# A change to a kernel

A Trainium2 kernel in raw Bass. Each change is traced through the code before it is run; then its result is given, and at the end why.

## The inputs

From the reference program:

~~~python
kernel_name = 'mk_cond_seq_d2_seqx_r4_4821d2'
~~~

The reference program's inputs, by name, type and shape:

~~~text
x: float32 [8, 512, 256]
cond_256: float32 [8, 64]
L0_cond_norm_w: float32 [256, 64]
L0_cond_up_w: float32 [2048, 256]
L0_cond_down_w: float32 [256, 1024]
L1_cond_attn_gamma_w: float32 [256, 64]
L1_cond_attn_beta_w: float32 [256, 64]
L1_cond_W_q: float32 [256, 256]
L1_cond_W_k: float32 [256, 256]
L1_cond_W_v: float32 [256, 256]
L1_cond_W_o: float32 [256, 256]
L1_cond_attn_alpha_w: float32 [256, 64]
L1_cond_ffn_gamma_w: float32 [256, 64]
L1_cond_ffn_beta_w: float32 [256, 64]
L1_cond_gate_w: float32 [1024, 256]
L1_cond_hidden_w: float32 [1024, 256]
L1_cond_out_w: float32 [256, 1024]
L1_cond_out_b: float32 [256]
L1_cond_ffn_alpha_w: float32 [256, 64]
~~~

## The kernel

This version passes the check below. Parts that the changes do not touch are left out, as marked.

~~~python
import concourse.bass as bass
from concourse import mybir
from contextlib import ExitStack
def cond_seq_kernel(nc, x_tok, xT, condT, norm_wT, up_wT, down_wT, agam_wT, abet_wT, wqT, wkT, wvT, woT,
                    aalpha_wT, fgam_wT, fbet_wT, gate_wT, hidden_wT, out_wT, out_b, falpha_wT, out):
    f32 = mybir.dt.float32
    f32r = mybir.dt.float32r
    bf16 = mybir.dt.bfloat16
    ALU = mybir.AluOpType
    ACT = mybir.ActivationFunctionType
    AX = mybir.AxisListType
    P = 128
    B = condT.shape[1]
    C = condT.shape[0]
    D = norm_wT.shape[1]
    KD = D // P
    S = xT.shape[0] * P // B
    T = S // P
    FF = down_wT.shape[0]
    KF = FF // P
    NH = gate_wT.shape[1] // P
    HD = 16
    G = 4
    J = 4
    W = 512
    EPS = 1e-6
    ROUND = 1.5 * 2.0 ** 23
    QMAX = 127.0
    PARTS = ((0, 0), (0, 1), (1, 0))
    ROWS = 3 * HD
    SROWS = ROWS + 2
    ctx = ExitStack()
    with ctx:
        def sb(stack, name, shape, dt=f32):
            return stack.enter_context(nc.sbuf_tensor(name, shape, dt))
        def sem(name):
            return ctx.enter_context(nc.semaphore(name))
        def dram(name, shape):
            return nc.dram_tensor(name, shape, f32, kind="Internal").ap()
# ... lines 40 to 42 left out
        psum = [ctx.enter_context(nc.psum_tensor(f"bank{i}", [P, W], f32)) for i in range(8)]
# ... lines 44 to 121 left out
                   qT_copied: 1, down_done: 1, x1_done: 4, ms_done: 1, rstd_done: 2, ms2_done: 1,
                   rstd2_done: 1, xn_transposed: 1, xa_done: 1,
                   x1_stored[0]: 1, x1_stored[1]: 1, x1_stored[2]: 1, x1_stored[3]: 1,
                   xa_stored[0]: 1, xa_stored[1]: 1}
        vext_zeroed = sem("vext_zeroed")
        ones_ready = sem("ones_ready")
        xa_loaded = sem("xa_loaded")
        x1_loaded = [sem(f"x1_loaded{m}") for m in range(2)]
        aalpha_loaded = sem("aalpha_loaded")
        falpha_loaded = sem("falpha_loaded")
        pair_full = [sem("bank_a_full"), sem("bank_b_full")]
        pair_free = [sem("bank_a_free"), sem("bank_b_free")]
        q_in_high = sem("q_in_high")
        q_in_low = sem("q_in_low")
        f_in_high = sem("f_in_high")
        f_in_low = sem("f_in_low")
        qkv_projected = sem("qkv_projected")
        qk_high = sem("qk_high")
        stacked = [sem(f"stacked{m}") for m in range(2)]
        raw_full = sem("raw_full")
        raw_read = sem("raw_read")
        shift_high = sem("shift_high")
        shift_loaded = sem("shift_loaded")
        score_full = sem("score_full")
        exp_done = sem("exp_done")
        pv_done = sem("pv_done")
        o_read = sem("o_read")
        norm_steps = sem("norm_steps")
        on_done = sem("on_done")
        on_high = sem("on_high")
        on_low = sem("on_low")
        wo_done = sem("wo_done")
        x2_done = [sem(f"x2_done{m}") for m in range(2)]
        square3_done = sem("square3_done")
        ms3_done = sem("ms3_done")
        rstd3_done = sem("rstd3_done")
        xn3_done = sem("xn3_done")
        x2_biased = sem("x2_biased")
        tanh_done = sem("tanh_done")
        prod_high = sem("prod_high")
        prod_low = sem("prod_low")
        ffn_projected = sem("ffn_projected")
        product_done = sem("product_done")
        y_done = sem("y_done")
        y_stored = [sem(f"y_stored{m}") for m in range(2)]
        CREDIT2 = {pair_free[0]: 1, pair_free[1]: 1, raw_read: 2, exp_done: 1, pv_done: 2, o_read: 1, on_low: 1,
                   shift_loaded: 1, ffn_projected: 2, wo_done: 1, prod_low: 1, q_in_low: 1, f_in_low: 2,
                   x2_done[0]: 1, x2_done[1]: 1, y_done: 2, y_stored[0]: 1, y_stored[1]: 1}
        def credited(s, value):
            return value + CREDIT1.get(s, CREDIT2.get(s, 0))
        def live(tile, lag):
            return tile is None or 0 <= tile - lag < B * T
        with nc.Block() as block:
            @block.sync
            def _(sp):
                sp.dma_start(up_st[:], up_wT.rearrange("(k p) n -> p k n", p=P)).then_inc(weight_loaded[0], 16)
                sp.dma_start(down_st[:], down_wT.rearrange("(k p) n -> p k n", p=P)).then_inc(down_loaded, 16)
                for n in (1, 2, 3, 5, 6, 7):
                    dst, _, src = pairs[n]
                    sp.dma_start(dst[:], src.rearrange("(k p) n -> p k n", p=P)).then_inc(weight_loaded[n], 16)
                sp.wait_ge(ostage_zeroed, 1)
                wo_rows = woT.rearrange("(g j d) n -> j d g n", g=G, j=J)
                for j in range(J):
                    sp.dma_start(o_st[32 * j:32 * j + HD, :, :], wo_rows[j]).then_inc(weight_loaded[4], 16)
                sp.wait_ge(alpha_done, 3)
                sp.dma_start(alpha_dram, alpha_sb[:].rearrange("b a n -> b (a n)")).then_inc(alpha_stored, 16)
                sp.wait_ge(alpha_stored, 16)
            @block.scalar
            def _(act):
                act.dma_start(cond_sb[:], condT).then_inc(small_loaded, 16)
                for n, w in enumerate((norm_wT, agam_wT, abet_wT, fgam_wT, fbet_wT, aalpha_wT, falpha_wT)):
                    act.dma_start(vec_w[:, n, :], w).then_inc(small_loaded, 16)
                act.dma_start(outb_sb[:], out_b.partition_broadcast(B)).then_inc(small_loaded, 16)
                for n, (src, dst, _) in enumerate(pairs):
                    act.wait_ge(weight_loaded[n], 64 if n == 4 else 16)
                    nc.scalar.activation(dst[0][:], src[:], ACT.Copy).then_inc(high_done, 1)
            @block.gpsimd
            def _(pool):
                for s, value in list(CREDIT1.items()) + list(CREDIT2.items()):
                    nc.gpsimd.sem_inc(s, value)
                nc.gpsimd.memset(o_st[:], 0.0).then_inc(ostage_zeroed, 1)
                nc.gpsimd.memset(minus_half[:], -0.5)
                nc.gpsimd.memset(ones[:], 1.0).then_inc(consts_ready, 1)
                nc.gpsimd.memset(ident[:], 0.0).then_inc(consts_ready, 1)
                nc.gpsimd.memset(identb[:], 0.0).then_inc(consts_ready, 1)
                pool.wait_ge(consts_ready, 3)
                for m in (ident, identb):
                    nc.gpsimd.affine_select(out=m[:], in_=m[:], compare_op=ALU.not_equal, fill=1.0, base=0,
                                            pattern=[[-1, P]], channel_multiplier=1).then_inc(consts_ready, 1)
            @block.tensor
            def _(pe):
                pe.wait_ge(small_loaded, 16 * 9)
                for v in range(5):
                    for k in range(KD):
                        last = nc.tensor.matmul(psum[0][:, (v * KD + k) * B:(v * KD + k + 1) * B],
                                                vec_w[:, v, k * P:(k + 1) * P], cond_sb[:], start=True, stop=True)
                last.then_inc(vectors_done, 1)
                for v in range(2):
                    last = nc.tensor.matmul(psum[1][0:B, v * D:(v + 1) * D], cond_sb[:], vec_w[:, 5 + v, :],
                                            start=True, stop=True)
                last.then_inc(vectors_done, 1)
                pe.wait_ge(consts_ready, 5)
                pe.wait_ge(down_steps, 1)
                nc.tensor.matmul(psum[2][:, 0:1], ones[:], absum[:], start=True, stop=True).then_inc(mean_summed, 1)
            @block.vector
            def _(dve):
                dve.wait_ge(vectors_done, 1)
                vectors = psum[0][:, 0:5 * KD * B].rearrange("p (v b) -> p b v", b=B)
                nc.vector.tensor_scalar(par[:, :, 0:KD], vectors[:, :, 0:KD], 1.0, None, ALU.add)
                nc.vector.tensor_copy(par[:, :, KD:], vectors[:, :, KD:])
                dve.wait_ge(vectors_done, 2)
# ... lines 233 to 244 left out
                dve.wait_ge(down_steps, 2)
                nc.vector.tensor_scalar(wdeq[:], mean[:], 1.0 / QMAX, None, ALU.mult)
                nc.vector.reciprocal(wscale[:], mean[:]).then_inc(down_steps, 1)
                dve.wait_ge(down_steps, 3)
# ... lines 249 to 253 left out
                dve.wait_ge(down_steps, 5)
                nc.vector.tensor_scalar(down_q[:], down_st[:], ROUND, None, ALU.subtract)
                for n, (src, dst, _) in enumerate(pairs):
                    dve.wait_ge(high_done, n + 1)
# ... lines 258 to 287 left out
        UP, DOWN, NORM, STORE = 1, 2, 3, 4
        def back(b, t, lag):
            return b + (t - lag) // T, (t - lag) % T, b * T + (t - lag)
        def load_tile(sp, b, t, tile):
            if live(tile, 0):
                b, t, n = back(b, t, 0)
                sp.wait_ge(x1_done, credited(x1_done, n - 3))
                sp.dma_start(xt[:, t, :], x_tok[b, t * P:(t + 1) * P, :]).then_inc(xt_loaded[t], 16)
                sp.wait_ge(x_scaled, credited(x_scaled, n - 1))
                sp.dma_start(xk[:, t % 2, :, :], xT[n, :, :, :]).then_inc(xk_loaded[t % 2], 16)
# ... lines 298 to 322 left out
            def act_gelu(j):
                b, t, n = back(b0, t0, UP)
                act.wait_ge(up_gate_done, 2 * n + j + 1)
                act.wait_ge(rstd_done, credited(rstd_done, n + 1))
                act.wait_ge(h_done, credited(h_done, 2 * n + j - 1))
                nc.scalar.activation(gelu[:, j, :], gate_bank[j][:], ACT.Gelu, scale=rstd[:, t % 2:t % 2 + 1]) \
                    .then_inc(gelu_done, 1)
# ... lines 330 to 356 left out
        def pe_tile(pe, b0, t0, tile):
            def up(j):
                b, t, n = back(b0, t0, UP)
                for bank, col, free, full in ((gate_bank[j], FF + j * W, gelu_done, up_gate_done),
                                              (val_bank[j], j * W, h_done, up_val_done)):
                    pe.wait_ge(free, credited(free, 2 * n + j - 1))
                    steps = [(a, m, k) for k in range(KD) for a, m in PARTS]
                    for i, (a, m, k) in enumerate(steps):
                        last = nc.tensor.matmul(bank[:], xs_part[a][:, t % 2, k, :], up_w[m][:, k, col:col + W],
                                                start=(i == 0), stop=(i == len(steps) - 1))
                    last.then_inc(full, 1)
# ... lines 368 to 370 left out
            if live(tile, DOWN):
# ... lines 372 to 374 left out
                for k in range(KF):
                    last = nc.tensor.transpose(tr_bank[:, k * P:(k + 1) * P], h_q[:, t % 2, k * P:(k + 1) * P],
                                               identb[:])
                last.then_inc(q_transposed, 1)
            if live(tile, UP):
                up(1)
                nc.tensor.nop().then_inc(up_done, 1)
            if live(tile, DOWN):
                b, t, m = back(b0, t0, DOWN)
                pe.wait_ge(qT_copied, credited(qT_copied, m + 1))
                pe.wait_ge(x1_done, credited(x1_done, m))
                for k in range(KF):
                    last = nc.tensor.matmul(down_bank[:, 0:D], qT[:, k * P:(k + 1) * P], down_q[:, k, :],
                                            start=(k == 0), stop=(k == KF - 1))
                last.then_inc(down_done, 1)
            if live(tile, NORM):
# ... lines 391 to 393 left out
                for k in range(KD):
                    last = nc.tensor.transpose(xn_bank[:, k * P:(k + 1) * P], xn[:, k * P:(k + 1) * P], ident[:])
                last.then_inc(xn_transposed, 1)
        def dve_tile(dve, b0, t0, tile):
            if live(tile, 0):
                b, t, n = back(b0, t0, 0)
                if t == 0:
                    dve.wait_ge(x_scaled, credited(x_scaled, n))
                    nc.vector.tensor_scalar(cur_scale[:], par[:, b, SCALE0:SCALE0 + KD], 1.0, None, ALU.mult) \
                        .then_inc(scale_ready, 1)
                dve.wait_ge(x_scaled, credited(x_scaled, n + 1))
# ... lines 405 to 414 left out
            def gate(j):
                b, t, n = back(b0, t0, UP)
                dve.wait_ge(up_val_done, 2 * n + j + 1)
                dve.wait_ge(gelu_done, credited(gelu_done, 2 * n + j + 1))
                nc.vector.scalar_tensor_tensor(h[:, j * W:(j + 1) * W], val_bank[j][:],
                                               rstd[:, t % 2:t % 2 + 1], gelu[:, j, :], ALU.mult, ALU.mult) \
                    .then_inc(h_done, 1)
            if live(tile, UP):
                gate(0)
            if live(tile, NORM):
                b, t, m = back(b0, t0, NORM)
                dve.wait_ge(rstd2_done, credited(rstd2_done, m + 1))
                dve.wait_ge(xn_transposed, credited(xn_transposed, m))
                nc.vector.tensor_scalar(xn[:], x1t[:, t, :], rstd2[:], None, ALU.mult).then_inc(xn_done, 1)
            if live(tile, UP):
                b, t, n = back(b0, t0, UP)
# ... lines 431 to 434 left out
                dve.wait_ge(scale_steps, 4 * n + 1)
                nc.vector.tensor_scalar(amax[:, 1:2], amax[:, 0:1], 1e-5, None, ALU.max).then_inc(scale_steps, 1)
                dve.wait_ge(scale_steps, 4 * n + 2)
                nc.vector.reciprocal(amax[:, 2:3], amax[:, 1:2]).then_inc(scale_steps, 1)
                nc.vector.tensor_tensor(dequant[:, t % 2:t % 2 + 1], amax[:, 1:2], wdeq[:], ALU.mult) \
                    .then_inc(dequant_done, 1)
                dve.wait_ge(scale_steps, 4 * n + 3)
                nc.vector.tensor_scalar(amax[:, 3:4], amax[:, 2:3], QMAX, None, ALU.mult).then_inc(scale_steps, 1)
                dve.wait_ge(scale_steps, 4 * n + 4)
                nc.vector.tensor_scalar(h_rounded[:], h[:], amax[:, 3:4], ROUND, ALU.mult, ALU.add) \
# ... lines 445 to 449 left out
            if live(tile, DOWN):
                b, t, m = back(b0, t0, DOWN)
                dve.wait_ge(down_done, credited(down_done, m + 1))
                dve.wait_ge(dequant_done, m + 1)
                if tile is None or m >= T:
                    dve.wait_ge(x1_stored[t], credited(x1_stored[t], b * 16))
                nc.vector.scalar_tensor_tensor(x1t[:, t, :], down_bank[:, 0:D], dequant[:, t % 2:t % 2 + 1],
                                               xt[:, t, :], ALU.mult, ALU.add).then_inc(x1_done, 1)
            if live(tile, NORM):
                b, t, m = back(b0, t0, NORM)
                dve.wait_ge(xn_transposed, credited(xn_transposed, m + 1))
                if tile is None or m >= 2:
                    dve.wait_ge(xa_stored[t % 2], credited(xa_stored[t % 2], (b * 2 + t // 2) * 16))
                for k in range(KD):
# ... lines 464 to 467 left out
        def phase1_program(eng, tile_step):
            for t in range(T):
                tile_step(eng, 0, t, t)
            with eng.Fori(1, B) as b:
                for t in range(T):
                    tile_step(eng, b, t, None)
            for t in range(STORE):
                tile_step(eng, B, t, B * T + t)
        with nc.Block() as block:
            @block.sync
            def _(sp):
                phase1_program(sp, load_tile)
            @block.scalar
            def _(act):
                phase1_program(act, act_tile)
                for t in range(T):
                    act.wait_ge(x1_stored[t], credited(x1_stored[t], B * 16))
                for s in range(2):
                    act.wait_ge(xa_stored[s], credited(xa_stored[s], B * T // 2 * 16))
            @block.gpsimd
            def _(pool):
                phase1_program(pool, pool_tile)
            @block.tensor
            def _(pe):
                phase1_program(pe, pe_tile)
            @block.vector
            def _(dve):
                phase1_program(dve, dve_tile)
        phase1.close()
        q_stack = sb(ctx, "q_stack", [P, 2 * G, S], f32r)
# ... lines 498 to 521 left out
        ab = psum[6:8]
        SOFTMAX_SCALE = HD ** -0.5
        HALF = T // 2
        RAW = J * T + 1
        STACK = 12 * 16
        RESERVED = NH - 2
        def staging(m, w):
            if m == 0:
                return split[:, 2 + w, :], split[:, 6 + w, :]
            return hid[0][:, RESERVED + w, :], hid[1][:, RESERVED + w, :]
        def xa_split_act(act, c, first=False):
            act.wait_ge(xa_loaded, (c + 1) * 16)
            if not first:
                act.wait_ge(qkv_projected, c)
            nc.scalar.activation(xa_part[0][:].rearrange("p k (t n) -> p t k n", t=T), x_in[:], ACT.Copy) \
                .then_inc(q_in_high, 1)
        def xa_split_pool(pool, c):
            pool.wait_ge(q_in_high, c + 1)
            nc.gpsimd.tensor_tensor(xa_part[1][:].rearrange("p k (t n) -> p t k n", t=T), x_in[:],
                                    xa_part[0][:].rearrange("p k (t n) -> p t k n", t=T).bitcast(f32),
                                    ALU.subtract).then_inc(q_in_low, 1)
        PROJECTION = [(a, m, k) for k in range(KD) for a, m in PARTS]
        def qk_pe(pe, c, m, w, use, h):
            if h == 0:
                pe.wait_ge(q_in_low, credited(q_in_low, c + 1))
                pe.wait_ge(pair_free[w], credited(pair_free[w], use))
            weight = (wq, wk)[w]
            for i in (range(3) if h == 0 else range(3, 6)):
                a, wp, k = PROJECTION[i]
                last = nc.tensor.matmul(ab[w][:], weight[wp][:, k, m * P:(m + 1) * P], xa_part[a][:, k, :],
                                        start=(i == 0), stop=(i == 5))
            if h == 1:
                last.then_inc(pair_full[w], 1)
        def qk_act(act, m, w, use):
            act.wait_ge(pair_full[w], use + 1)
            nc.scalar.activation(staging(m, w)[0], ab[w][:], ACT.Copy, scale=SOFTMAX_SCALE if w == 0 else 1.0) \
                .then_inc(qk_high, 1)
        def qk_dve(dve, m, w, n):
            dve.wait_ge(qk_high, n + w + 1)
            high, low = staging(m, w)
            nc.vector.scalar_tensor_tensor(low, ab[w][:], SOFTMAX_SCALE if w == 0 else 1.0, high.bitcast(f32),
                                           ALU.mult, ALU.subtract).then_inc(pair_free[w], 1)
        def stack_sp(sp, m, use):
            for w, stack, parts in ((0, q_stack, (0, 0, 1)), (1, k_stack, (0, 1, 0))):
                sp.wait_ge(pair_free[w], credited(pair_free[w], use + 1))
                for half in range(2):
                    for r, part in enumerate(parts):
                        sp.dma_start(stack[64 * half + HD * r:64 * half + HD * (r + 1), G * m:G * m + G, :].bitcast(f32),
                                     staging(m, w)[part][64 * half:64 * half + 64, :].bitcast(f32)) \
                            .then_inc(stacked[m], 16)
        def v_pe(pe, c, m, use, h):
            if h == 0:
                pe.wait_ge(q_in_low, credited(q_in_low, c + 1))
                pe.wait_ge(pair_free[m], credited(pair_free[m], use))
            tok = (m * HALF + h) * P
            for i, (a, wp, k) in enumerate(PROJECTION):
                last = nc.tensor.matmul(ab[m][:, h * D:(h + 1) * D], xa_part[a][:, k, tok:tok + P],
                                        wv[wp][:, k, :], start=(i == 0), stop=(i == 5))
            if h == 1:
                last.then_inc(pair_full[m], 1)
        def v_dve(dve, c, m, use):
            dve.wait_ge(pv_done, credited(pv_done, c * 16))
            dve.wait_ge(pair_full[m], use + 1)
            nc.vector.tensor_scalar(v_ext[:, m * HALF:(m + 1) * HALF, :, 0:HD],
                                    ab[m][:].rearrange("p (t h d) -> p t h d", t=HALF, d=HD), 1.0, None, ALU.mult) \
                .then_inc(pair_free[m], 1)
        def raw_score(pe, b, g, s):
            j, qt = s // T, s % T
            half, slot = j % 2, 2 * g + j // 2
            idx = RAW * g + s
            if s == 0 and g % 2 == 0:
                pe.wait_ge(stacked[g // 2], (b + 1) * STACK)
            pe.wait_ge(raw_read, credited(raw_read, b * (RAW * G) + (idx - 1)))
            rows = slice(64 * half, 64 * half + ROWS)
            nc.tensor.matmul(raw_bank[idx % 2][:], q_stack[rows, slot, qt * P:(qt + 1) * P], k_stack[rows, slot, :],
                             start=True, stop=True).then_inc(raw_full, 1)
        def maxima_transposed(pe, b, g):
            idx = RAW * g + J * T
            pe.wait_ge(raw_read, credited(raw_read, b * (RAW * G) + idx))
            nc.tensor.transpose(raw_bank[idx % 2][0:J * T, 0:P], rowmax[:], ident[:]).then_inc(raw_full, 1)
        def maximum_dve(dve, b, g, s):
            j, qt = s // T, s % T
            idx = RAW * g + s
            col = (j % 2) * 8 + (j // 2) * T + qt
            dve.wait_ge(raw_full, b * (RAW * G) + (idx + 1))
            nc.vector.reduce_max(rowmax[:, col:col + 1], raw_bank[idx % 2][:], AX.X).then_inc(raw_read, 1)
        def shift_dve(dve, b, g):
            idx = RAW * g + J * T
            dve.wait_ge(raw_full, b * (RAW * G) + (idx + 1))
            dve.wait_ge(shift_loaded, credited(shift_loaded, (b * G + g) * 64))
            src = raw_bank[idx % 2][0:J * T, 0:P]
            nc.vector.tensor_scalar(shift[0][:], src, -1.0, None, ALU.mult).then_inc(shift_high, 1)
            dve.wait_ge(shift_high, b * G + (g + 1))
            nc.vector.scalar_tensor_tensor(shift[1][:], src, -1.0, shift[0][:].bitcast(f32), ALU.mult,
                                           ALU.subtract).then_inc(raw_read, 1)
        def shift_sp(sp, b, g):
            sp.wait_ge(raw_read, credited(raw_read, b * (RAW * G) + RAW * (g + 1)))
            for half in range(2):
                for part in range(2):
                    row = 64 * half + ROWS + part
                    sp.dma_start(q_stack[row:row + 1, 2 * g:2 * g + 2, :].bitcast(f32),
                                 shift[part][8 * half:8 * half + 8, :].bitcast(f32)).then_inc(shift_loaded, 16)
        def score_pe(pe, b, g, kt, j):
            half, slot = j % 2, 2 * g + j // 2
            c = 16 * g + J * kt + j
            pe.wait_ge(exp_done, credited(exp_done, b * 64 + (c - 2 if c >= 3 else 0)))
            rows = slice(64 * half, 64 * half + SROWS)
            nc.tensor.matmul(score_bank[c % 3][:], k_stack[rows, slot, kt * P:(kt + 1) * P], q_stack[rows, slot, :],
                             start=True, stop=True).then_inc(score_full, 1)
        def exp_act(act, b, g, kt, j):
            if j == 0:
                act.wait_ge(pv_done, credited(pv_done, b * 16 + (4 * g + kt - 1)))
            c = 16 * g + J * kt + j
            act.wait_ge(score_full, b * 64 + (c + 1))
            nc.scalar.activation(probs[:, (kt % 2) * J + j, :], score_bank[c % 3][:], ACT.Exp).then_inc(exp_done, 1)
        def values_pe(pe, b, g, kt, u=None):
            if u is not None:
                for m in range(2):
                    pe.wait_ge(pair_free[m], credited(pair_free[m], u + 1))
            pe.wait_ge(exp_done, credited(exp_done, b * 64 + (16 * g + J * (kt + 1))))
            if kt == 0:
                pe.wait_ge(o_read, credited(o_read, b * G + g))
            for j in range(J):
                last = nc.tensor.matmul(o_bank[32 * j:32 * j + HD + 1, :], v_ext[:, kt, J * g + j, :],
                                        probs[:, (kt % 2) * J + j, :], start=(kt == 0), stop=(kt == T - 1))
            last.then_inc(pv_done, 1)
        def normalise_dve(dve, b, g):
            dve.wait_ge(pv_done, credited(pv_done, b * 16 + 4 * (g + 1)))
            nc.vector.transpose(o_tok[:], o_bank[:]).then_inc(o_read, 1)
            blocks = o_tok[:].rearrange("p (q d) -> p q d", d=32)
            dve.wait_ge(o_read, credited(o_read, b * G + (g + 1)))
            nc.vector.reciprocal(inv_sum[:], blocks[:, :, HD:HD + 1]).then_inc(norm_steps, 1)
            dve.wait_ge(norm_steps, b * (2 * G) + (2 * g + 1))
            nc.vector.tensor_tensor(blocks, blocks, inv_sum[:].broadcast_to([P, S // 32, 32]), ALU.mult) \
                .then_inc(norm_steps, 1)
            dve.wait_ge(norm_steps, b * (2 * G) + (2 * g + 2))
            dve.wait_ge(on_low, credited(on_low, b * G + g))
            nc.vector.transpose(o_sb[:], o_tok[:]).then_inc(on_done, 1)
        def normalise_act(act, b, g, staged):
            act.wait_ge(on_done, b * G + (g + 1))
            if g == 0:
                act.wait_ge(wo_done, credited(wo_done, b))
            if g == 2:
                act.wait_ge(stacked[0], staged * STACK)
            nc.scalar.activation(split[:, g, :], o_sb[:], ACT.Copy).then_inc(on_high, 1)
        def normalise_pool(pool, b, g):
            pool.wait_ge(on_high, b * G + (g + 1))
            nc.gpsimd.tensor_tensor(split[:, 4 + g, :], o_sb[:], split[:, g, :].bitcast(f32), ALU.subtract) \
                .then_inc(on_low, 1)
        def bank_view(m):
            return ab[m][:].rearrange("p (t n) -> p t n", t=HALF)
        def halves(tile, m):
            return tile[:, m * HALF:(m + 1) * HALF, :]
        def by_tiles(tile):
            return tile[:].rearrange("p (t n) -> p t n", t=HALF)
        def wo_pe(pe, c, t, use, h):
            m = t // HALF
            if h == 0 and t == 0:
                pe.wait_ge(on_low, credited(on_low, c * G + G))
            if h == 0 and t % HALF == 0:
                pe.wait_ge(pair_free[m], credited(pair_free[m], use))
            steps = [(a, wp, g) for g in range(G) for a, wp in PARTS]
            for i in (range(6) if h == 0 else range(6, 12)):
                a, wp, g = steps[i]
                last = nc.tensor.matmul(ab[m][:, (t % HALF) * D:(t % HALF + 1) * D],
                                        split[:, 4 * a + g, t * P:(t + 1) * P], wo[wp][:, g, :],
                                        start=(i == 0), stop=(i == len(steps) - 1))
            if h == 1 and t % HALF == HALF - 1:
                last.then_inc(pair_full[m], 1)
            if h == 1 and t == T - 1:
                nc.tensor.nop().then_inc(wo_done, 1)
        def wo_dve(dve, c, m, use):
            dve.wait_ge(aalpha_loaded, (c + 1) * 16)
            dve.wait_ge(pair_full[m], use + 1)
            dve.wait_ge(y_done, credited(y_done, 2 * c))
            nc.vector.tensor_tensor(by_tiles(scratch[m]), bank_view(m),
                                    aalpha[:].unsqueeze(1).broadcast_to([P, HALF, D]), ALU.mult) \
                .then_inc(pair_free[m], 1)
            dve.wait_ge(x1_loaded[m], (c + 1) * 16)
            dve.wait_ge(pair_free[m], credited(pair_free[m], use + 1))
            nc.vector.tensor_tensor(halves(x2, m), halves(x2, m), by_tiles(scratch[m]), ALU.add) \
                .then_inc(x2_done[m], 1)
        def squares_act(act, c):
            for t in range(T):
                m = t // HALF
                act.wait_ge(x2_done[m], credited(x2_done[m], c + 1))
                last = nc.scalar.activation(scratch[m][:, (t % HALF) * D:(t % HALF + 1) * D], x2[:, t, :], ACT.Square,
                                            accum_out=ss3[:, t:t + 1])
            last.then_inc(square3_done, 1)
        def mean_dve(dve, c):
            dve.wait_ge(square3_done, c + 1)
            nc.vector.tensor_scalar(ms3[:], ss3[:], 1.0 / D, EPS, ALU.mult, ALU.add).then_inc(ms3_done, 1)
        def rstd_pool(pool, c):
            pool.wait_ge(ms3_done, c + 1)
            nc.gpsimd.tensor_tensor(rstd3[:], ms3[:], minus_half[:], ALU.pow).then_inc(rstd3_done, 1)
        def normed_dve(dve, c, splits):
            dve.wait_ge(rstd3_done, c + 1)
            dve.wait_ge(q_in_low, credited(q_in_low, splits))
            for t in range(T):
                last = nc.vector.tensor_scalar(xn3[:, t, :], x2[:, t, :], rstd3[:, t:t + 1], None, ALU.mult)
            last.then_inc(xn3_done, 1)
        def bias_pool(pool, c):
            pool.wait_ge(falpha_loaded, (c + 1) * 16)
            pool.wait_ge(xn3_done, c + 1)
            nc.gpsimd.tensor_tensor(x2[:], x2[:], falpha[:, 1:2, :].broadcast_to([P, T, D]), ALU.add) \
                .then_inc(x2_biased, 1)
        def xf_pe(pe, c, use):
            pe.wait_ge(xn3_done, c + 1)
            for k in range(KD):
                pe.wait_ge(pair_free[k], credited(pair_free[k], use))
                for t in range(T):
                    last = nc.tensor.transpose(ab[k][:, t * P:(t + 1) * P], xn3[:, t, k * P:(k + 1) * P], ident[:])
                last.then_inc(pair_full[k], 1)
        def xf_dve(dve, c, use):
            for k in range(KD):
                dve.wait_ge(pair_full[k], use + 1)
            for k in range(KD):
                nc.vector.tensor_scalar(x_in[:, :, k, :], ab[k][:].rearrange("p (t n) -> p t n", t=T),
                                        par[:, c, FGAM + k:FGAM + k + 1], par[:, c, FBET + k:FBET + k + 1],
                                        ALU.mult, ALU.add).then_inc(pair_free[k], 1)
        def xf_act(act, c, use):
            act.wait_ge(ffn_projected, credited(ffn_projected, c))
            for k in range(KD):
                act.wait_ge(pair_free[k], credited(pair_free[k], use + 1))
                nc.scalar.activation(xf_part[0][:, k, :].rearrange("p (t n) -> p t n", t=T), x_in[:, :, k, :],
                                     ACT.Copy).then_inc(f_in_high, 1)
        def xf_pool(pool, c):
            for k in range(KD):
                pool.wait_ge(f_in_high, KD * c + (k + 1))
                nc.gpsimd.tensor_tensor(xf_part[1][:, k, :].rearrange("p (t n) -> p t n", t=T), x_in[:, :, k, :],
                                        xf_part[0][:, k, :].rearrange("p (t n) -> p t n", t=T).bitcast(f32),
                                        ALU.subtract).then_inc(f_in_low, 1)
        def hidden_pe(pe, c, n, f, use, h):
            if h == 0:
                pe.wait_ge(f_in_low, credited(f_in_low, KD * (c + 1)))
                pe.wait_ge(pair_free[n], credited(pair_free[n], use + f))
            weight = (gate_w, hidden_w)[n]
            for i in (range(3) if h == 0 else range(3, 6)):
                a, wp, k = PROJECTION[i]
                last = nc.tensor.matmul(ab[n][:], weight[wp][:, k, f * P:(f + 1) * P], xf_part[a][:, k, :],
                                        start=(i == 0), stop=(i == 5))
            if h == 1:
                last.then_inc(pair_full[n], 1)
                if n == 1 and f == NH - 1:
                    nc.tensor.nop().then_inc(ffn_projected, 1)
        def gate_act(act, c, f, use):
            act.wait_ge(pair_full[0], use + (f + 1))
            if f > 0:
                act.wait_ge(pair_free[1], credited(pair_free[1], use + f))
            nc.scalar.activation(scratch[0][:], ab[0][:], ACT.Tanh, scale=0.5).then_inc(tanh_done, 1)
        def gate_dve(dve, c, f):
            dve.wait_ge(tanh_done, c * NH + (f + 1))
            nc.vector.scalar_tensor_tensor(scratch[0][:], scratch[0][:], 1.0, ab[0][:], ALU.add, ALU.mult) \
                .then_inc(pair_free[0], 1)
        def product_dve(dve, c, f, use):
            dve.wait_ge(pair_free[0], credited(pair_free[0], use + (f + 1)))
            dve.wait_ge(prod_low, credited(prod_low, c * NH + f))
            dve.wait_ge(pair_full[1], use + (f + 1))
            nc.vector.scalar_tensor_tensor(scratch[1][:], scratch[0][:], 0.5, ab[1][:], ALU.mult, ALU.mult) \
                .then_inc(pair_free[1], 1)
        def product_act(act, c, f, use, staged):
            if f == RESERVED:
                act.wait_ge(stacked[1], staged * STACK)
            act.wait_ge(pair_free[1], credited(pair_free[1], use + (f + 1)))
            nc.scalar.activation(hid[0][:, f, :], scratch[1][:], ACT.Copy).then_inc(prod_high, 1)
        def product_pool(pool, c, f):
            pool.wait_ge(prod_high, c * NH + (f + 1))
            nc.gpsimd.tensor_tensor(hid[1][:, f, :], scratch[1][:], hid[0][:, f, :].bitcast(f32), ALU.subtract) \
                .then_inc(prod_low, 1)
        def out_pe(pe, c, t, half, use, h):
            m = t // HALF
            if h == 0 and half == 0:
                if t == 0:
                    pe.wait_ge(prod_low, credited(prod_low, c * NH + NH))
                if t % HALF == 0:
                    pe.wait_ge(pair_free[m], credited(pair_free[m], use))
            steps = [(a, wp, f) for f in range(NH) for a, wp in PARTS]
            n = len(steps) // 4
            first = (2 * half + h) * n
            for i in range(first, first + n):
                a, wp, f = steps[i]
                last = nc.tensor.matmul(ab[m][:, (t % HALF) * D:(t % HALF + 1) * D], hid[a][:, f, t * P:(t + 1) * P],
                                        out_w[wp][:, f, :], start=(i == 0), stop=(i == len(steps) - 1))
            if t % HALF == HALF - 1 and half == 1 and h == 1:
                last.then_inc(pair_full[m], 1)
        def out_dve(dve, c, m, use):
            dve.wait_ge(falpha_loaded, (c + 1) * 16)
            dve.wait_ge(prod_low, credited(prod_low, c * NH + NH))
            dve.wait_ge(pair_full[m], use + 1)
            nc.vector.tensor_tensor(by_tiles(scratch[m]), bank_view(m), falpha[:, 0:1, :].broadcast_to([P, HALF, D]),
                                    ALU.mult).then_inc(pair_free[m], 1)
        def out_pool(pool, c, m, use):
            pool.wait_ge(x2_biased, c + 1)
            pool.wait_ge(pair_free[m], credited(pair_free[m], use + 1))
            nc.gpsimd.tensor_tensor(halves(x2, m), halves(x2, m), by_tiles(scratch[m]), ALU.add).then_inc(y_done, 1)
        STEPS = G * T
        FFN_PIECES = [(what, f) for f in range(NH) for what in ("gate", "hidden")] + [("gap",)] + \
                     [("out", t, half) for t in range(T) for half in range(2)]
        HEAD = {0: [("v", 0), ("v", 1)], 1: [("qk", 1, 0), ("qk", 1, 1)], 2: [("wo", t) for t in range(T)],
                3: [("qk", 0, 0)], 4: [("qk", 0, 1), ("xf",)]}
        FIRST_FFN = 6
        RAWS = ((2, 1, 1, 1), (2, 1, 2, 1), (2, 1, 1, 1), (0, 0, 0, 0))
        def plan(ffn, following):
            table = [[] for _ in range(STEPS * J)]
            left = list(FFN_PIECES) if ffn else []
            for n in range(STEPS):
                pieces = [p for p in HEAD.get(n, []) if (ffn or p[0] not in ("wo", "xf"))
                          and (following or p[:2] != ("qk", 0))]
                if n >= FIRST_FFN and left:
                    steps_left = STEPS - n
                    take = -(-len(left) // steps_left)
# ... lines 833 to 838 left out
        def finished(table, lag):
            out_table = [[] for _ in range(STEPS * J + 1)]
            for pos, parts in enumerate(table):
                for p, h in parts:
                    if h == 1:
                        out_table[min(pos + lag, STEPS * J)].append(p)
            return out_table
        def uses(ffn, following):
            at, n = {}, 0
            for stage, there in (("v", True), (("qk", 1), True), ("wo", ffn), (("qk", 0), following), ("xf", ffn)):
                at[stage] = n
                n += 1 if there else 0
            at["hidden"] = n
            at["out"] = n + NH
            return at, (n + NH + 1 if ffn else n)
        BEFORE = 1
        USES_FIRST, USES_LOOP = uses(False, True)[1], uses(True, True)[1]
        def piece_pe(pe, b, u, at, p, h):
            if p[0] == "v":
                v_pe(pe, b, p[1], u + at["v"], h)
            elif p[0] == "qk":
                m, w = p[1:]
                qk_pe(pe, b if m == 1 else b + 1, m, w, u + at["qk", m], h)
                if (m, w, h) == (1, 1, 1):
                    nc.tensor.nop().then_inc(qkv_projected, 1)
            elif p[0] == "wo":
                wo_pe(pe, b - 1, p[1], u + at["wo"], h)
            elif p[0] == "xf":
                if h == 1:
                    xf_pe(pe, b - 1, u + at["xf"])
            elif p[0] == "gap":
                pass
            elif p[0] == "out":
                out_pe(pe, b - 1, p[1], p[2], u + at["out"], h)
            else:
                hidden_pe(pe, b - 1, 0 if p[0] == "gate" else 1, p[1], u + at["hidden"], h)
        def piece_act(act, b, u, at, p, staged, late):
            if p[0] == "hidden" and late:
                product_act(act, b - 1, p[1], u + at["hidden"], staged)
            elif p[0] == "gate" and not late:
                gate_act(act, b - 1, p[1], u + at["hidden"])
            elif p[0] == "qk" and not late:
                qk_act(act, p[1], p[2], u + at["qk", p[1]])
        def piece_dve(dve, b, u, at, p):
            if p[0] == "v":
                v_dve(dve, b, p[1], u + at["v"])
            elif p[0] == "qk":
                qk_dve(dve, p[1], p[2], 4 * b + (2 if p[1] == 1 else 4))
            elif p[0] == "wo" and p[1] % HALF == HALF - 1:
                wo_dve(dve, b - 1, p[1] // HALF, u + at["wo"])
            elif p[0] == "xf":
                xf_dve(dve, b - 1, u + at["xf"])
            elif p[0] == "gate":
                gate_dve(dve, b - 1, p[1])
            elif p[0] == "hidden":
                product_dve(dve, b - 1, p[1], u + at["hidden"])
            elif p[0] == "out" and p[1] % HALF == HALF - 1 and p[2] == 1:
                out_dve(dve, b - 1, p[1] // HALF, u + at["out"])
        def piece_pool(pool, b, u, at, p):
            if p[0] == "hidden":
                product_pool(pool, b - 1, p[1])
            elif p[0] == "out" and p[1] % HALF == HALF - 1 and p[2] == 1:
                out_pool(pool, b - 1, p[1] // HALF, u + at["out"])
        SPLIT_AT = 2 * J
        SQUARES_AT = 3 * J + 2
        MEAN_AT = 3 * J + 3
        NORMED_AT = 4 * J + 1
        XF_AT = 4 * J + 4
        def last_of(b, g):
            return (b, g - 1) if g > 0 else (b - 1, G - 1)
        def pe_batch(pe, b, u, ffn, following):
            table, at = plan(ffn, following), uses(ffn, following)[0]
            for pos in range(STEPS * J):
                n, j = pos // J, pos % J
                g, kt = n // T, n % T
                if pos % (T * J) == 0:
                    pe.wait_ge(shift_loaded, credited(shift_loaded, (b * G + (g + 1)) * 64))
                score_pe(pe, b, g, kt, j)
                nb, ng = (b, g + 1) if g + 1 < G else (b + 1, 0)
                if g + 1 < G or following:
                    for s in raws_at(kt, j):
                        raw_score(pe, nb, ng, s)
                    if (kt, j) == (T - 1, 1):
                        maxima_transposed(pe, nb, ng)
                if j == 1 and (n > 0 or ffn):
                    pb, pg = last_of(b, g) if kt == 0 else (b, g)
                    values_pe(pe, pb, pg, (kt - 1) % T, u + at["v"] if n == 1 else None)
                for p, h in table[pos]:
                    piece_pe(pe, b, u, at, p, h)
        def raws_at(kt, j):
            first = sum(sum(r) for r in RAWS[:kt]) + sum(RAWS[kt][:j])
            return range(first, first + RAWS[kt][j])
        def act_batch(act, b, u, ffn, following):
            table, at = plan(ffn, following), uses(ffn, following)[0]
            early, late = finished(table, 0), finished(table, 1)
            for pos in range(STEPS * J + 1):
                n, j = pos // J, pos % J
                g, kt = n // T, n % T
                if n < STEPS:
                    exp_act(act, b, g, kt, j)
                    if (kt, j) == (1, 0) and (g > 0 or ffn):
                        pb, pg = last_of(b, g)
                        normalise_act(act, pb, pg, b + 2 if following else b + 1)
                if pos == SPLIT_AT and following:
                    xa_split_act(act, b + 1)
                if ffn and pos == SQUARES_AT:
                    squares_act(act, b - 1)
                if ffn and pos == XF_AT:
                    xf_act(act, b - 1, u + at["xf"])
                for p in early[pos]:
                    piece_act(act, b, u, at, p, b + 1, False)
                for p in late[pos]:
                    piece_act(act, b, u, at, p, b + 1, True)
        def dve_batch(dve, b, u, ffn, following):
            table, at = plan(ffn, following), uses(ffn, following)[0]
            done = finished(table, 1)
            for pos in range(STEPS * J + 1):
                n, j = pos // J, pos % J
                g, kt = n // T, n % T
                nb, ng = (b, g + 1) if g + 1 < G else (b + 1, 0)
                if n < STEPS and (g + 1 < G or following):
                    for s in raws_at(kt, j):
                        maximum_dve(dve, nb, ng, s)
                    if (kt, j) == (T - 1, 1):
                        shift_dve(dve, nb, ng)
                if n < STEPS and (kt, j) == (0, 2) and (g > 0 or ffn):
                    normalise_dve(dve, *last_of(b, g))
                if ffn and pos == MEAN_AT:
                    mean_dve(dve, b - 1)
                if ffn and pos == NORMED_AT:
                    normed_dve(dve, b - 1, b + 2 if following else b + 1)
                for p in done[pos]:
                    piece_dve(dve, b, u, at, p)
        def pool_batch(pool, b, u, ffn, following):
            table, at = plan(ffn, following), uses(ffn, following)[0]
            done = finished(table, 3)
            for pos in range(STEPS * J + 1):
                n, j = pos // J, pos % J
                g, kt = n // T, n % T
                if n < STEPS and (kt, j) == (1, 0) and (g > 0 or ffn):
                    normalise_pool(pool, *last_of(b, g))
                if pos == SPLIT_AT and following:
                    xa_split_pool(pool, b + 1)
                if ffn and pos == MEAN_AT:
                    rstd_pool(pool, b - 1)
                if ffn and pos == XF_AT:
                    xf_pool(pool, b - 1)
                    bias_pool(pool, b - 1)
                for p in done[pos]:
                    piece_pool(pool, b, u, at, p)
        def sp_x1(sp, c):
            for m in range(2):
                sp.wait_ge(y_stored[m], credited(y_stored[m], c * 16))
                sp.dma_start(halves(x2, m), x1_dram[c].rearrange("t p n -> p t n")[:, m * HALF:(m + 1) * HALF, :]) \
                    .then_inc(x1_loaded[m], 16)
            sp.wait_ge(x2_done[1], credited(x2_done[1], c))
            sp.dma_start(aalpha[:], alpha_dram[c, 0:D].partition_broadcast(P)).then_inc(aalpha_loaded, 16)
            sp.wait_ge(y_done, credited(y_done, 2 * c))
            sp.dma_start(falpha[:], alpha_dram[c, D:3 * D].rearrange("(a n) -> a n", a=2).partition_broadcast(P)) \
                .then_inc(falpha_loaded, 16)
        def sp_xa(sp, c):
            sp.dma_start(x_in[:], xa_dram[c].rearrange("t p k n -> p t k n")).then_inc(xa_loaded, 16)
        def sp_store(sp, c):
            for m in range(2):
                sp.wait_ge(y_done, credited(y_done, 2 * c + (m + 1)))
                sp.dma_start(out[c, m * HALF * P:(m + 1) * HALF * P, :].rearrange("(t p) n -> p t n", p=P),
                             halves(x2, m)).then_inc(y_stored[m], 16)
        def sp_batch(sp, b, u, ffn, following):
            at = uses(ffn, following)[0]
            if following:
                sp.wait_ge(q_in_low, credited(q_in_low, b + 1))
                if ffn:
                    sp.wait_ge(f_in_low, credited(f_in_low, (b - 1) * KD))
                sp_xa(sp, b + 1)
            if ffn:
                sp_x1(sp, b - 1)
            stack_sp(sp, 1, u + at["qk", 1])
            shift_sp(sp, b, 1)
            shift_sp(sp, b, 2)
            if following:
                sp.wait_ge(score_full, b * 64 + 32)
                stack_sp(sp, 0, u + at["qk", 0])
            shift_sp(sp, b, 3)
            if following:
                shift_sp(sp, b + 1, 0)
            if ffn:
                sp_store(sp, b - 1)
        END = BEFORE + USES_FIRST + (B - 2) * USES_LOOP + uses(True, False)[1]
        def sp_before(sp):
            sp_xa(sp, 0)
            sp.wait_ge(ones_ready, 1)
            stack_sp(sp, 0, 0)
            shift_sp(sp, 0, 0)
        def sp_after(sp):
            sp_x1(sp, B - 1)
            sp_store(sp, B - 1)
            for m in range(2):
                sp.wait_ge(y_stored[m], credited(y_stored[m], B * 16))
        def act_before(act):
            xa_split_act(act, 0, first=True)
            for w in range(2):
                qk_act(act, 0, w, 0)
        def act_after(act):
            normalise_act(act, B - 1, G - 1, B)
            squares_act(act, B - 1)
            xf_act(act, B - 1, END + 1)
            for f in range(NH):
                gate_act(act, B - 1, f, END + 2)
                product_act(act, B - 1, f, END + 2, B)
        def pool_before(pool):
            xa_split_pool(pool, 0)
        def pool_after(pool):
            normalise_pool(pool, B - 1, G - 1)
            rstd_pool(pool, B - 1)
            xf_pool(pool, B - 1)
            bias_pool(pool, B - 1)
            for f in range(NH):
                product_pool(pool, B - 1, f)
            for m in range(2):
                out_pool(pool, B - 1, m, END + 2 + NH)
        def pe_before(pe):
            for w in range(2):
                for h in range(2):
                    qk_pe(pe, 0, 0, w, 0, h)
            for s in range(J * T):
                raw_score(pe, 0, 0, s)
            maxima_transposed(pe, 0, 0)
# ... lines 1066 to 1079 left out
        def dve_before(dve):
            nc.vector.memset(o_bank[:], 0.0)
            dve.wait_ge(ones_ready, 1)
            for w in range(2):
                qk_dve(dve, 0, w, 0)
            for s in range(J * T):
                maximum_dve(dve, 0, 0, s)
            shift_dve(dve, 0, 0)
        def dve_after(dve):
            normalise_dve(dve, B - 1, G - 1)
            for m in range(2):
                wo_dve(dve, B - 1, m, END)
            mean_dve(dve, B - 1)
            normed_dve(dve, B - 1, B)
            xf_dve(dve, B - 1, END + 1)
            for f in range(NH):
                gate_dve(dve, B - 1, f)
                product_dve(dve, B - 1, f, END + 2)
            for m in range(2):
                out_dve(dve, B - 1, m, END + 2 + NH)
        def phase2_program(eng, before, batch, after):
            before(eng)
            batch(eng, 0, BEFORE, False, True)
            with eng.Fori(0, B - 2) as i:
                batch(eng, i + 1, i * USES_LOOP + (BEFORE + USES_FIRST), True, True)
            batch(eng, B - 1, BEFORE + USES_FIRST + (B - 2) * USES_LOOP, True, False)
            after(eng)
        with nc.Block() as block:
            @block.sync
            def _(sp):
                phase2_program(sp, sp_before, sp_batch, sp_after)
            @block.scalar
            def _(act):
                phase2_program(act, act_before, act_batch, act_after)
            @block.gpsimd
            def _(pool):
                nc.gpsimd.memset(v_ext[:, :, :, HD:HD + 1], 1.0)
                nc.gpsimd.memset(k_stack[:].bitcast(f32), 1.0).then_inc(ones_ready, 1)
                phase2_program(pool, pool_before, pool_batch, pool_after)
            @block.tensor
            def _(pe):
                phase2_program(pe, pe_before, pe_batch, pe_after)
            @block.vector
            def _(dve):
                phase2_program(dve, dve_before, dve_batch, dve_after)
def kernel(x, cond_256, L0_cond_norm_w, L0_cond_up_w, L0_cond_down_w, L1_cond_attn_gamma_w, L1_cond_attn_beta_w,
# ... lines 1126 to 1133 left out
    def t(w):
        return np.ascontiguousarray(np.asarray(w).T)
    def by_slots(w):
        w = np.asarray(w).reshape(2, 4, 2, 16, width)
        return t(w.transpose(0, 2, 3, 1, 4).reshape(width, width))
# ... lines 1139 to 1149 left out
    args = [nc.dram_tensor(name, a.shape, mybir.dt.from_np(a.dtype), kind="ExternalInput").ap()
            for name, a in arrays.items()]
    out = nc.dram_tensor("out", x.shape, mybir.dt.float32, kind="ExternalOutput").ap()
# ... lines 1153 to 1156 left out
~~~

## The check

Each version is built for the chip and then run in the instruction-level simulator with its race detector on. The run must end, and the outputs must be finite and agree with the reference within bounds. A version can fail by a data race, a semaphore race, a deadlock, NaN or inf, wrong values, a read of memory that it has not written, or a refusal by the build. The simulator fills memory that was never written with NaN and refuses most reads of bytes that still belong to an earlier tile. The race detector takes semaphore waits and drains, with what follows from them, as order. Queue order serves between TensorE's matmuls and transposes, except in the row-tile case below; on another engine it does not order a compute instruction's write after an earlier compute instruction's read, whatever the distance. It also counts as data races, when nothing orders them, two engines on one PSUM bank and 32-partition quadrant, reads included; two matmuls from different row tiles of one tiling mode into one bank and quadrant; and two Pool instructions in which different Q7 cores both read or both write the same 16 partitions, the cores being counted from each operand's start partition. A wait on an engine's compute instruction covers its earlier compute instructions. Most reads of SBUF or PSUM bytes last written under another tensor's name are refused, padding included.

## Change 1, to the kernel above

~~~diff
--- before.py
+++ after.py
@@ -161,7 +161,7 @@
         prod_high = sem("prod_high")
         prod_low = sem("prod_low")
         ffn_projected = sem("ffn_projected")
-        product_done = sem("product_done")
+        stack_open = sem("stack_open")
         y_done = sem("y_done")
         y_stored = [sem(f"y_stored{m}") for m in range(2)]
         CREDIT2 = {pair_free[0]: 1, pair_free[1]: 1, raw_read: 2, exp_done: 1, pv_done: 2, o_read: 1, on_low: 1,
@@ -561,9 +561,10 @@
             high, low = staging(m, w)
             nc.vector.scalar_tensor_tensor(low, ab[w][:], SOFTMAX_SCALE if w == 0 else 1.0, high.bitcast(f32),
                                            ALU.mult, ALU.subtract).then_inc(pair_free[w], 1)
-        def stack_sp(sp, m, use):
+        def stack_sp(sp, m, use=None):
             for w, stack, parts in ((0, q_stack, (0, 0, 1)), (1, k_stack, (0, 1, 0))):
-                sp.wait_ge(pair_free[w], credited(pair_free[w], use + 1))
+                if use is not None:
+                    sp.wait_ge(pair_free[w], credited(pair_free[w], use + 1))
                 for half in range(2):
                     for r, part in enumerate(parts):
                         sp.dma_start(stack[64 * half + HD * r:64 * half + HD * (r + 1), G * m:G * m + G, :].bitcast(f32),
@@ -913,7 +914,12 @@
                 g, kt = n // T, n % T
                 if pos % (T * J) == 0:
                     pe.wait_ge(shift_loaded, credited(shift_loaded, (b * G + (g + 1)) * 64))
+                if pos == 2 * T * J and following:
+                    for w in range(2):
+                        pe.wait_ge(pair_free[w], credited(pair_free[w], u + at["qk", 0] + 1))
                 score_pe(pe, b, g, kt, j)
+                if pos == 2 * T * J and following:
+                    nc.tensor.nop().then_inc(stack_open, 1)
                 nb, ng = (b, g + 1) if g + 1 < G else (b + 1, 0)
                 if g + 1 < G or following:
                     for s in raws_at(kt, j):
@@ -1016,8 +1022,8 @@
             shift_sp(sp, b, 1)
             shift_sp(sp, b, 2)
             if following:
-                sp.wait_ge(score_full, b * 64 + 32)
-                stack_sp(sp, 0, u + at["qk", 0])
+                sp.wait_ge(stack_open, b + 1)
+                stack_sp(sp, 0)
             shift_sp(sp, b, 3)
             if following:
                 shift_sp(sp, b + 1, 0)
~~~

### Trace

1. The diff, hunk by hunk.
   - The name `product_done` becomes `stack_open`, still one semaphore. It gets no entry in `CREDIT2`.
   - `stack_sp` gets `use=None` and skips its two `pair_free` waits when no use is given. It touches `q_stack`, `k_stack` and the `staging` tiles.
   - `pe_batch`, at `pos == 2 * T * J and following`, waits on `pair_free[0]` and `pair_free[1]`. After `score_pe` it issues a `nop` that increments `stack_open`.
   - `sp_batch` replaces the wait `score_full >= b * 64 + 32` by `stack_open >= b + 1` and calls `stack_sp(sp, 0)` without a use.

2. Names. Every printed mention of `product_done` is its declaration, so the rename leaves no printed user behind. `stack_open` starts at 0 and only PE raises it, once per batch with `following`. Batch 0 raises it to 1, batch i+1 in the loop to i+2, and batch B-2 to B-1. Batch B-1 has `following` False, so it neither raises nor waits. SP waits for 1, i+2 and so on up to B-1. The counts match, and no other increment can meet the wait.

3. The other callers of `stack_sp`. `sp_before` calls `stack_sp(sp, 0, 0)`; 0 is not None, so its waits stay. `stack_sp(sp, 1, u + at["qk", 1])` also keeps its waits. Only the call for m = 0 inside a batch loses them.

4. Is the source of the moved DMA still written before it is read? The DMAs read `split[:, 2 + w, :]` and `split[:, 6 + w, :]`. The high part is written by ACT in `qk_act`, which increments `qk_high`. DVE waits `dve.wait_ge(qk_high, n + w + 1)`, writes the low part and increments `pair_free[w]`. PE now waits for `u + at["qk", 0] + 1` plus credit 1 on both banks, then runs the score and the nop, and SP waits on the nop. The value is the same one SP waited for before (`use + 1` with `use = u + at["qk", 0]`). The chain ACT, DVE, PE, SP carries the order. The reverse hazard, the rewriting of `split` slots 2 and 3, is still held by `act.wait_ge(stacked[0], staged * STACK)` in `normalise_act`.

5. Can the PE waits deadlock? `T` is 4 (`W` is 512 and a stack spans `S`), so `2 * T * J` is 32. `HEAD` puts `("qk", 0, 0)` at n = 3 and `("qk", 0, 1)` at n = 4, positions 12 to 19. The body of `plan` is partly left out, but `qk` pieces belong to those steps. DVE takes them one position later, by about 20. PE at position 32 already waits for group 2's shift, `(b * G + 3) * 64`. That shift comes from `shift_dve` at (kt, j) = (3, 1) of group 1, position 29, later on DVE than `qk_dve`. So when the shift has arrived, both `pair_free` values are there. These waits add no cycle.

6. Can SP's wait deadlock? SP runs `shift_sp(sp, b, 1)`, `shift_sp(sp, b, 2)`, then waits `stack_open`. PE reaches position 32 on group 2's shift, which SP has issued by then. The score there waits for `exp_done` at b*64 + 30 plus credit, which ACT supplies from scores 0 to 29. Group 3's shift, which follows on SP, is first needed at position 48. `stacked[0]` for batch b+1 is needed by raw scores at g = 3. Nothing waits backwards.

7. What must finish before the DMA overwrites the stack? With m = 0 the destination is slots 0 to 3 of both stacks. Scores with g = 0 and 1, c = 0 to 31, read `slot = 2 * g + j // 2`, that is slots 0 to 3. Scores 30 and 31 (g = 1, kt = 3, j = 2 and 3) read slot 3. Score 32 reads slot 4, which is not written. The old wait `score_full >= b * 64 + 32` named score 31 directly.

8. Does anything besides the nop cover scores 30 and 31? The `exp_done` wait of score 32 reaches only scores up to 29. The shift wait reaches the transpose at position 29, after score 29. The `pair_free` waits are earlier still. So the order of the DMA after scores 30 and 31 rests on the nop alone.

9. Is the nop enough? The Trainium skill's PSUM page says a nop is a sequencer instruction whose increment can fire while an earlier matmul is still in flight, so on silicon the nop is not a completion signal. The stated check says that a wait on an engine's compute instruction covers its earlier compute instructions, and that queue order serves between TensorE instructions. Under that rule the nop, queued after scores 0 to 32, orders their reads ahead of SP's DMAs. Whether the detector sets sequencer nops apart is not stated. Two of the earlier nops do not settle it: `qkv_projected` is doubled by ACT's own `pair_full[1]` wait, and `wo_done` by `x2_done`. The suspicion stays open as a risk, closed only by the stated rule.

10. Write after write on the stacks. The previous stacking DMAs were awaited by PE through `stacked[g // 2]` before its raw scores, and the shift rows 48 and 49 of each half are disjoint from rows 0 to 47. PE's later nop carries that order to SP. The `k_stack` ones rows are not touched. Raw scores of groups 0 and 1 precede position 32 on the same queue, with their `raw_read` consumed.

11. Legality. A nop with an increment is already used on this engine within the loop, and the waits take expressions of the same form. There are no new shapes or space.

12. Weighing. Counts, deadlock and the staging order close. The riskiest access is the DMA into slot 3 against scores 30 and 31, closed by `nc.tensor.nop().then_inc(stack_open, 1)` under the stated rule that a wait covers the engine's earlier instructions. The forecast is a pass; if it fails, a data race at that place is the likeliest form.

Verdict before the run: it passes the check (chance of passing: 66 in 100).

### Result

The version failed with a data race.

~~~text
RaceCondition: Single-core race (core 0)
WRITE(q_stack) without proper synchronization with prior op READ(q_stack) which is PE instruction #1527, but this WRITE is only synchronized with PE instructions through #1522. The current op is SDMA packets on HWDGE queue of SP (qSPDynamicHW) engines 0,1,2,3,4,5,6,7,8,9,10,11,12,13,14,15 (#115 on engine 0).
Prior Instruction I-3310 :  PE Matmult wait:S[exp_done]>=29 out=[dt.float32@bank0_set:[[512, 128], [1, 512]]] in=[dt.float32r@q_stack_set+1536:[[4096, 50], [1, 512]], dt.float32r@k_stack_set+1920:[[4096, 50], [1, 128]]] start_tensor_calc=True stop_tensor_calc=True tile_size=(64, 128) tile_position=(0, 0)  update:S[score_full]++1
Current Instruction I-1771 :  SP DMACopy wait:S[stack_open]>=1 out=[dt.float32@q_stack_set:[[4096, 16], [512, 4], [1, 512]]] in=[dt.float32@split_set+1024:[[4096, 64], [1, 1], [1, 512]]] queue=qSPDynamicHW mode=Copy oob_is_err=True cce_op=AluOpType.bypass single_packet=False ant_dge_precooked=False  update:S[stacked0]+=16
~~~

## Trying a fix

The prior read is score 30 of batch 0: `q_stack_set+1536` is slot 3, `k_stack_set+1920` is slot 3 at kt = 3, and `exp_done>=29` is 28 plus credit 1. The current write is SP's stacking DMA behind `stack_open>=1`. Order stops at PE #1522, which fits the transpose of position 29: four `values_pe` matmuls follow it, then score 30 as #1527. Group 2's shift wait supplies that much. The added `nc.tensor.nop().then_inc(stack_open, 1)` supplies nothing more, since a nop signals issue and not completion of earlier matmuls. Replacing SP's `score_full` wait by it set off the race. A repair must show score 31 complete before the DMA; waiting on PE keeps SP's single gate.

~~~diff
--- before.py
+++ after.py
@@ -920,4 +920,5 @@
                 score_pe(pe, b, g, kt, j)
                 if pos == 2 * T * J and following:
+                    pe.wait_ge(score_full, b * 64 + 32)
                     nc.tensor.nop().then_inc(stack_open, 1)
                 nb, ng = (b, g + 1) if g + 1 < G else (b + 1, 0)
~~~

PE now observes score 31's completion, and with it all earlier matmuls, before the nop raises `stack_open`; SP inherits that order. The count 32 is the one SP used before. Score 32's increment follows the counted ones in queue order, so the wait stays sound. Scores 0 to 31 need nothing issued later, so no cycle arises. The remaining risk is whether the nop also carries the `pair_free` order for the DMA's source; the order through #1522 suggests that it does. Chance of passing: 88 in 100.

The patched version passed the check.

The pass confirms that PE's wait on `score_full` before the nop closes the race; the patched version was not run on a chip. It does not test whether the nop carries the `pair_free` order, and the order through #1522 did not suggest it either. SP's own `raw_read` wait in `shift_sp(sp, b, 2)` already reaches that transpose. It also covers `qk_dve`, which precedes that `shift_dve` on DVE if the left-out lines of `plan` keep the `qk` pieces in their `HEAD` steps. The patch cures the fault and keeps SP's single gate. It gives up one overlap: PE can issue nothing behind the nop until score 31 has finished. The consumer of `up_done`, another nop's semaphore, is not printed, so that place stays unproven.

## Why change 1 failed

The rule comes from the Trainium skill's PSUM page: the sequencer executes a nop once earlier instructions are dispatched, so its increment can fire while a matmul is in flight. It passes on only what PE had waited for or drained. Before the change, SP waited on `score_full`, which score 31's own matmul raises on completion. The hazard therefore exists on a chip; how often it would strike is not run.

The trace in hindsight. Step 9 went wrong. Steps 7 and 8 had found the exact reads, and step 9 quoted the skill's warning that the nop is not a completion signal, then closed the matter with "a wait on an engine's compute instruction covers its earlier compute instructions". It assumed without support that a sequencer-only nop counts as such an instruction. The other rule it used, queue order between TensorE instructions, cannot order a PE read before an SP DMA's write.

The printed code showed the difference. The removed `sp.wait_ge(score_full, b * 64 + 32)` waited on an increment attached to a matmul, and the new nop had no such wait in front of it. Step 8 had the arithmetic that left scores 30 and 31 unproven.

Step 12 leans on the same false closing, though it names the right place and kind of failure as the alternative. Step 10 holds, since it rests on waits that PE had already made. The counts of steps 2, 5 and 6 hold, and the patched version's pass showed no second fault.

To carry over. When a wait on a matmul's own increment is replaced by a wait on a PE nop, count only the matmuls that PE's semaphore waits or a drain before the nop, or the waiting engine's own waits, already prove finished, and compare that with the last read that must precede the write.
